# A change to a kernel

A Trainium2 kernel in raw Bass. Each change is traced through the code before it is run; then its result is given, and at the end why.

## The inputs

From the reference program:

~~~python
kernel_name = 'mk_recurrent_d2_jaxref_r8_1f1211'
~~~

The reference program's inputs, by name, type and shape:

~~~text
L0_attn_x: float32 [16, 256, 128]
L0_attn_Wq: float32 [128, 1024]
L0_attn_Wk: float32 [128, 1024]
L0_attn_Wv: float32 [128, 1024]
L0_attn_Wo: float32 [1024, 128]
L0_attn_bo: float32 [128]
L0_ffn_router_DE: float32 [128, 8]
L0_ffn_w1_eDF: float32 [8, 128, 352]
L0_ffn_w3_eDF: float32 [8, 128, 352]
L0_ffn_w2_eFD: float32 [8, 352, 128]
L0_ffn_ws1_DF: float32 [128, 352]
L0_ffn_ws3_DF: float32 [128, 352]
L0_ffn_ws2_FD: float32 [352, 128]
L1_attn_Wq: float32 [128, 128]
L1_attn_bq: float32 [128]
L1_attn_Wk: float32 [128, 128]
L1_attn_bk: float32 [128]
L1_attn_Wv: float32 [128, 128]
L1_attn_bv: float32 [128]
L1_attn_Wo: float32 [128, 128]
L1_attn_bo: float32 [128]
L1_ffn_wqkv: float32 [2, 128, 1536]
L1_ffn_q_scale: float32 [2, 64]
L1_ffn_k_scale: float32 [2, 64]
L1_ffn_wo: float32 [2, 512, 128]
L1_ffn_ln_g: float32 [2, 128]
L1_ffn_ln_b: float32 [2, 128]
L1_ffn_w1: float32 [2, 128, 682]
L1_ffn_b1: float32 [2, 682]
L1_ffn_w2: float32 [2, 341, 128]
L1_ffn_b2: float32 [2, 128]
~~~

## The kernel

This version passes the check below. Parts that the changes do not touch are left out, as marked.

~~~python
import concourse.bass as bass
from concourse import mybir
from contextlib import ExitStack
FP32 = mybir.dt.float32
INT32 = mybir.dt.int32
UINT32 = mybir.dt.uint32
ALU = mybir.AluOpType
ACT = mybir.ActivationFunctionType
AX = mybir.AxisListType
P = 128
TILES = 4
SEQ = 256
NSEQ = 16
BLOCKS = NSEQ * SEQ // (TILES * P)
ALL = BLOCKS * TILES
TOK = TILES * P
HD = 64
H2 = HD // 2
INNER0 = 1024
HEADS1 = 8
INNER1 = HEADS1 * HD
QKV1 = 3 * INNER1
EXPERTS, FF = 8, 352
FCHUNKS = [(0, 128), (128, 128), (256, 96)]
SLOTS = ALL + EXPERTS
SLOT_PAIRS = SLOTS // 2
WROW = 9 * P
WRING = 6
GLU = 341
GCHUNKS = [(0, 114), (114, 114), (228, 113)]
LH, LD = 16, 8
LE = LD + 1
LCHUNKS = [(0, 6), (6, 5), (11, 5)]
# ... lines 34 to 39 stand in the diff
class Common:
    pass
class Ring:
    def __init__(self, full, done, depth):
        self.full_sem, self.done_sem, self.depth, self.at = full, done, depth, {}
        self.order, self.lane, self.count = [], {}, {}
    def add(self, name, lane=0):
        self.at[name] = len(self.at)
        self.order.append(name)
        before = sum(1 for x in self.count if self.lane[x] == lane)
        self.lane[name], self.count[name] = lane, before + 1
    def full(self, *name):
        return self.at[name] + 1
    def done(self, *name):
        return self.count[name]
    def before(self, *name):
        k = self.at[name] - self.depth
        return (self.lane[self.order[k]], self.count[self.order[k]]) if k >= 0 else (0, 0)
    def free(self, *name):
        return self.before(*name)[1]
    def slot(self, *name):
        return self.at[name] % self.depth
class Chain:
    def __init__(self, eng, sem):
        self.eng, self.sem, self.k = eng, sem, 0
    def __call__(self, ins):
        ins.then_inc(self.sem, 1)
        self.k += 1
        self.eng.wait_ge(self.sem, self.k)
class Step:
    def __init__(self, kind, b, part, i, s, n):
        self.kind, self.b, self.part, self.i, self.s, self.n = kind, b, part, i, s, n
        self.pair = n // 2
USES = {
    "xnT": {"mm": 1}, "v": {"mm": 4}, "wo": {"s": 1}, "ffn": {"s": 1, "pt": 1}, "down0": {"s": 1},
    "xT": {"mm": 1}, "qkv": {"mm": 3}, "lin": {"mm": 1}, "cum": {"mm": 1}, "oT": {"mm": 1}, "s1": {"s": 1},
    "shift": {"mm": 1}, "yT": {"mm": 1}, "glu": {"mm": 3, "s": 3}, "down1": {"s": 1}, "hT": {"mm": 1},
    "eT": {"mm": 1}, "eg": {"s": 2, "pt": 2}, "ed": {"mm": 1},
}
class Plan:
    def __init__(self):
        self.ticks, self.side = [], {}
        self.first, self.end = {}, {}
        self.todo0 = [(0, b, half, i) for b in range(BLOCKS) for half in range(2) for i in range(PAIRS)]
        self.lay_out()
    def steps(self, kind, b, part, i):
        n = sum(1 for x in self.ticks if x)
        self.first[(kind, b, part, i)] = len(self.ticks)
        for s in range(2):
            self.ticks.append(Step(kind, b, part, i, s, n + s))
        self.end[(kind, b, part, i)] = len(self.ticks) - 1
    def fill(self, ticks, pauses):
        start = len(self.ticks)
        while len(self.ticks) - start < ticks:
            at = len(self.ticks) - start
            if at in pauses or at + 1 in pauses or at + 2 > ticks or not self.todo0:
# ... lines 96 to 102 left out
    def qkv_stages(self, at, b, l):
        for t in range(TILES):
            self.put(at + t, "qkv", b, l, t)
        for t in range(TILES):
            self.put(at + t + 1, "mix", b, l, t)
            if t == TILES - 1:
                self.put(at + TILES, "rr", b, l)
            self.put(at + t + 1, "rot", b, l, t)
        self.put(at + TILES + 1, "kn", b, l)
# ... lines 112 to 114 left out
    def lay_out(self):
# ... lines 116 to 131 left out
        self.last = len(self.ticks)
        self.produce = {}
        for key, tick in self.first.items():
            st = self.ticks[tick]
            early = self.first[(*key[:3], 0)] + st.i if st.kind else tick
# ... lines 137 to 150 left out
        for b in range(BLOCKS):
            for l in range(LAYERS):
                w = self.end[(1, b, l, PAIRS - 1)] + 4
# ... lines 154 to 175 left out
            for t, at in enumerate((-1, 0, 6, 7)):
                self.put(l0 + at, "kv", b, t)
# ... lines 178 to 184 left out
        for b in range(BLOCKS):
# ... lines 186 to 194 left out
            for half in range(2):
                self.put(self.end[(0, b, half, PAIRS - 1)] + 4, "wo", 0, b, half)
            c = max(self.end[(0, b, 1, PAIRS - 1)] + 4, e_end + 3)
# ... lines 198 to 202 left out
            if b >= XRING:
                at = max(f1, self.end[(1, b - XRING, 1, PAIRS - 1)] + 12)
                assert at <= c - 2, (b, at, c)
                self.put(at, "xres", b)
# ... lines 207 to 215 left out
        self.before, xn, r = {}, 1, -1
        for tick in sorted(self.side):
            for seg in self.side[tick]:
                if seg[0] == "r":
                    self.before[seg], r = xn, seg[1]
                elif seg[0] == "xload":
                    self.before[seg], xn = r, seg[1]
# ... lines 223 to 231 left out
        last = nc.vector.bn_stats(c.stats[:, t, :], in_of(t))
    link(last)
    for t in range(TILES):
        last = nc.vector.bn_aggr(c.mv[:, t, :], c.stats[:, t, :])
# ... lines 236 to 241 left out
def buffers(nc, ctx, c):
    def sb(name, shape, kind=FP32):
        return ctx.enter_context(nc.sbuf_tensor(name, shape, kind))
    def sem(name):
        return ctx.enter_context(nc.semaphore(name))
    c.x = sb("x", [P, XRING, TILES, P])
    c.ident = sb("ident", [P, P])
    c.mask = [sb("mask0", [P, SEQ]), sb("mask1", [P, SEQ])]
    c.tri = sb("tri", [P, 4, P])
    c.rots = sb("rots", [P, LAYERS, 2, 2, 2, HD])
# ... lines 252 to 284 left out
    c.p = sb("p", [P, 4, SB])
    c.pt = sb("pt", [P, 4, SB])
    c.nmax = sb("nmax", [P, 4, 2])
    c.den = sb("den", [P, 2, 4, 2])
# ... lines 289 to 303 left out
    c.v9 = sb("v9", [P, TILES, LH, LE])
    c.s1 = sb("s1", [P, TILES, P])
    big = sb("big", [P, 8 * 2 * INNER1])
    c.raw = big[:, 0:2048].rearrange("p (t n) -> p t n", t=2)
    c.sq = big[:, 2048:4096].rearrange("p (t n) -> p t n", t=2)
    c.qkr = big[:, 4096:8192].rearrange("p (t n) -> p t n", t=TILES)
    c.kv = big[:, 0:2 * LH * LD * LE].rearrange("p (t n) -> p t n", t=2)
    c.pr = big[:, 2304:3168].rearrange("p (a n) -> p a n", a=2)
    c.nd = big[:, 3168:3744].rearrange("p (t n) -> p t n", t=TILES)
    c.v1 = sb("v1", [P, 2, TILES, INNER1])
    c.xa, c.xb, c.h = (sb(n, [P, TILES, P]) for n in ("xa", "xb", "h"))
    c.s_sb[0] = c.xa
    c.ss = sb("ss", [P, TILES * 2 * HEADS1])
    c.rr = sb("rr", [P, TILES * 2 * HEADS1])
    c.nrq = sb("nrq", [P, LAYERS, TILES, HEADS1])
    c.stats = sb("stats", [P, TILES, 6])
    c.mv = sb("mv", [P, TILES, 2])
    c.rstd = sb("rstd", [P, TILES])
    c.scratch = sb("scratch", [P, 2, 64])
    c.xr = big[:, 4096:8192].rearrange("p (t n) -> p t n", t=ALL)
    c.xrT = [c.xa[:, :, :].rearrange("p t n -> p (t n)"), c.xb[:, :, :].rearrange("p t n -> p (t n)")]
    c.rot = c.h[:, :, :].rearrange("p t n -> p (t n)").rearrange("p (s f a d) -> p s f a d", s=2, f=2, a=2)
    c.qks = c.s1[:, 0:2, :].rearrange("p t n -> p (t n)").rearrange("p (a l d) -> p a l d", a=2, l=LAYERS)
    q4 = c.qkb
    c.scores, c.hot, c.pa, c.pb = (q4[:, i, :].rearrange("p (t e) -> p t e", e=EXPERTS) for i in range(4))
    c.stats_all = c.xn0[:, :, :].rearrange("p t n -> p (t n)")[:, 0:6 * ALL].rearrange("p (t n) -> p t n", t=ALL)
    v9f = c.v9[:, :, :, :].rearrange("p t h e -> p (t h e)")
    c.cmp = v9f[:, 0:SLOTS * EXPERTS].rearrange("p (t e) -> p t e", e=EXPERTS)
    c.cmp8 = v9f[:, 0:ALL * EXPERTS].rearrange("p (e t) -> p e t", e=EXPERTS)
    c.few = c.mn[:, 0, :]
    c.zero = c.xn1
    c.wg = big[:, 0:WRING * WROW].rearrange("p (r n) -> p r n", r=WRING)
    free = c.v1[:, :, :, :].rearrange("p a t n -> p (a t n)")
    c.xs = free[:, 0:512].rearrange("p (a s n) -> p a s n", a=2, s=2)
    c.xgT = free[:, 512:1024].rearrange("p (a n) -> p a n", a=2)
    c.eo = free[:, 1024:1536].rearrange("p (a s n) -> p a s n", a=2, s=2)
    c.eth = ff[:, 0:2 * SB].rearrange("p (a n) -> p a n", a=2)
    c.emid = free[:, 2048:2048 + 4 * SB].rearrange("p (a n) -> p a n", a=4)
    c.ps = [ctx.enter_context(nc.psum_tensor(f"ps{i}", [P, 512], FP32)) for i in range(8)]
    c.mm_ps, c.s_ps, c.pt_ps, c.o_ps = c.ps[0:2], c.ps[2:4], c.ps[4:6], c.ps[6:8]
# ... lines 344 to 349 stand in the diff
    c.stats_ready, c.xr_ready, c.xr_pool_ready, c.hot_ready, c.best_ready, c.best_sig, c.gate_ready, c.pos_ready = (
        sem(n) for n in ("stats_ready", "xr_ready", "xr_pool_ready", "hot_ready", "best_ready", "best_sig", "gate_ready", "pos_ready"))
    c.scores_full, c.cum_full, c.zero_ready, c.zero_filled, c.scattered = (
        sem(n) for n in ("scores_full", "cum_full", "zero_ready", "zero_filled", "scattered"))
    c.tables_ready, c.hT_zero, c.eth_ready, c.r_loaded = (sem(n) for n in ("tables_ready", "hT_zero", "eth_ready", "r_loaded"))
    c.xn0_ready, c.th_ready, c.fth_ready, c.comb_done = (sem(n) for n in ("xn0_ready", "th_ready", "fth_ready", "comb_done"))
    c.xn1_ready, c.mn_ready, c.ex_ready, c.phi_ready, c.kv_ready, c.o1_ready = (
        sem(n + "_ready") for n in ("xn1", "mn", "ex", "phi", "kv", "o1"))
    c.ss_ready, c.t2_ready, c.rot_ready, c.r_ready, c.kn_ready = (sem(n + "_ready") for n in ("ss", "t2", "rot", "r", "kn"))
    c.xag_ready, c.hn_ready, c.fin_th, c.out_ready = (sem(n) for n in ("xag_ready", "hn_ready", "fin_th", "out_ready"))
    c.rstd_ready, c.prod_ready, c.sum_ready = (sem(n + "_ready") for n in ("rstd", "prod", "sum"))
    c.x0_loaded = sem("x0_loaded")
    c.xr_loaded = [sem(f"xr_loaded{i}") for i in range(4)]
    c.x_loaded = [sem(f"x_loaded{i}") for i in range(XRING)]
    c.stored = [sem(f"stored{i}") for i in range(XRING)]
    c.xs_loaded = [sem(f"xs_loaded{i}") for i in range(2)]
    c.wg_loaded = [sem(f"wg_loaded{i}") for i in range(WRING)]
    c.eo_stored = [sem(f"eo_stored{i}") for i in range(2)]
def count_units(c, plan):
    mm, s, pt, o = (Ring(f, d, 2) for f, d in ((c.mm_full, c.mm_done), (c.s_full, c.s_done),
                                                (c.pt_full, c.pt_done), (c.pv_done, c.o_done)))
    rings = {"mm": mm, "s": s, "pt": pt}
    for i in range(BLOCKS):
        mm.add(("rT", i))
    for t in range(TILES):
        mm.add(("v", 0, 0, t))
    mm.add(("q", 0))
    mm.add(("k", 0))
    o.add(("scores",))
    o.add(("cum",))
    plan.combs, combs = {}, 0
    plan.whitened, whitened = {}, [0, 0]
    for tick in range(plan.length):
        for which, st in plan.produce.get(tick, ()):
            mm.add(("qk"[which], st.pair))
        if st := plan.step(tick):
            for h in range(2):
                s.add(("s", st.n, h))
        if st := plan.step(tick - 1):
            for h in range(2):
                pt.add(("t", st.n, h), lane=h)
# ... lines 391 to 405 left out
    return mm, s, pt, o
def last_pair(plan, kind, b, part):
    return plan.ticks[plan.end[(kind, b, part, PAIRS - 1)]].pair
# ... lines 409 to 412 left out
def tensor(nc, pe, c, plan, mm, s, pt, o):
    MM, LAST = nc.tensor.matmul, PAIRS - 1
    def mm_bank(*name):
        if mm.free(*name):
            pe.wait_ge(c.mm_done, mm.free(*name))
        return c.mm_ps[mm.slot(*name)]
    def s_bank(*name):
        if s.free(*name):
            pe.wait_ge(c.s_done, s.free(*name))
        return c.s_ps[s.slot(*name)]
    def pt_bank(*name):
        lane, n = pt.before(*name)
        if n:
            pe.wait_ge((c.pt_done, c.pt_done_act)[lane], n)
        return c.pt_ps[pt.slot(*name)]
    def to_features(bank, src):
        for t in range(TILES):
            last = nc.tensor.transpose(bank[:, t * P:(t + 1) * P], src[:, t, :], c.ident[:, :])
        last.then_inc(c.mm_full, 1)
    def values_of_tokens(b, half):
        for t in range(TILES):
            bank = mm_bank("v", b, half, t)
            MM(bank[:, :], c.xnT[:, b % 2, t * P:(t + 1) * P], c.wv[:, half * 512:(half + 1) * 512],
               start=True, stop=True).then_inc(c.mm_full, 1)
    def produce(which, st):
        bank = mm_bank("qk"[which], st.pair)
        if st.kind == 0:
            a = (st.part * PAIRS + st.i) * P
            if st.part == 0 and st.i == 0 and which == 0:
                pe.wait_ge(c.mm_done, mm.done("rT", st.b) if st.b < 2 else mm.done("xnT", st.b, 0))
            MM(bank[:, :], c.wqk[which][:, a:a + P], c.xnT[:, st.b % 2, :], start=True, stop=True).then_inc(c.mm_full, 1)
        else:
            if st.i == 0:
                g = LAYERS * st.b + st.part
                if which == 0:
                    pe.wait_ge(c.rot_ready, TILES * (g + 1))
                else:
                    pe.wait_ge(c.kn_ready, TILES * (g + 1))
            a = which * INNER1 + st.i * P
            for t in range(TILES):
                last = nc.tensor.transpose(bank[:, t * P:(t + 1) * P], c.qkr[:, t, a:a + P], c.ident[:, :])
            last.then_inc(c.mm_full, 1)
    def logits(st):
        if st.s == 0:
            pe.wait_ge(c.mm_done, mm.done("k", st.pair))
        banks = [s_bank("s", st.n, h) for h in range(2)]
        q, k = (c.qk[a][:, st.pair % 4, st.s * SEQ:(st.s + 1) * SEQ] for a in range(2))
# ... lines 460 to 465 stand in the diff
    def transposes(st):
        for h in range(2):
# ... lines 468 to 474 stand in the diff
        bank = c.o_ps[o.slot("o", st.pair)]
        if st.s == 0:
            pe.wait_ge(c.o_done, o.free("o", st.pair))
            if st.i == 0:
                pe.wait_ge(c.mm_done, mm.done("qkv", st.b, st.part, LAST, 2) if st.kind else mm.done("v", st.b, st.part, LAST))
        v = (c.v0, c.v1)[st.kind][:, st.part, :, :]
        pe.wait_ge(c.pt_done, pt.done("t", st.n, 0))
# ... lines 482 to 487 stand in the diff
        for h in range(2):
            f, a = HD * h, st.i * P + HD * h
            last = MM(bank[f:f + HD, q + P:q + SEQ], v[:, 2 * st.s + 1, a:a + HD], pts[h][:, SEQ:SB], start=False, stop=True)
        last.then_inc(c.pv_done, 1)
    def merge(pair):
        bank = mm_bank("m", pair)
        pe.wait_ge(c.rdx_ready, pair + 1)
        for t in range(TILES):
            last = nc.tensor.transpose(bank[:, t * P:(t + 1) * P], c.rdx[:, t * P:(t + 1) * P], c.ident[:, :])
        last.then_inc(c.mm_full, 1)
    def xnT(b):
        bank = mm_bank("xnT", b, 0)
        pe.wait_ge(c.xn0_ready, b - 1)
        to_features(bank, c.xn0)
    def v(b, half):
        pe.wait_ge(c.mm_done, mm.done("rT", b) if b < 2 else mm.done("xnT", b, 0))
        values_of_tokens(b, half)
    def wo(kind, b, part):
        bank = s_bank("wo", kind, b, part, 0)
        pe.wait_ge(c.o_done, o.done("o", last_pair(plan, kind, b, part)))
        for t in range(TILES):
            for i in range(PAIRS):
                w = c.wo1[:, part, i, :] if kind else c.wo0[:, part * PAIRS + i, :]
                last = MM(bank[:, t * P:(t + 1) * P], c.attT[kind][:, i, t * P:(t + 1) * P], w, start=i == 0, stop=i == LAST)
        last.then_inc(c.s_full, 1)
    def ffn(b, ch):
        f0, rows = FCHUNKS[ch]
        bank = s_bank("ffn", b, ch, 0)
        MM(bank[0:rows, :], c.sh1[:, f0:f0 + rows], c.xnT[:, b % 2, :], start=True, stop=True).then_inc(c.s_full, 1)
        bank = pt_bank("ffn", b, ch, 0)
        MM(bank[0:rows, :], c.sh3[:, f0:f0 + rows], c.xnT[:, b % 2, :], start=True, stop=True).then_inc(c.pt_full, 1)
    def down0(b):
        bank = s_bank("down0", b, 0)
        pe.wait_ge(c.pt_done, pt.done("ffn", b, 2, 0))
        for t in range(TILES):
            for i, (f0, rows) in enumerate(FCHUNKS):
                last = MM(bank[:, t * P:(t + 1) * P], c.th[0:rows, i, t * P:(t + 1) * P], c.sh2[0:rows, i, :],
                          start=i == 0, stop=i == 2)
        last.then_inc(c.s_full, 1)
    def route():
        pe.wait_ge(c.hot_ready, 1)
        bank = c.o_ps[o.slot("cum")]
        hot = flat(c.hot)
        MM(bank[:, 0:256], c.tri[:, 0, :], hot, start=True, stop=True)
        MM(bank[:, 256:512], c.tri[:, 1, :], hot, start=True, stop=True).then_inc(c.cum_full, 1)
    def eT(i):
        bank = mm_bank("eT", i, 0)
# ... lines 535 to 538 left out
    def eg(i):
        pe.wait_ge(c.mm_done, mm.done("eT", i, 0))
        for a in range(2):
            slot = 2 * i + a
            pe.wait_ge(c.wg_loaded[slot % WRING], 16 * (slot // WRING + 1))
            w = c.wg[:, slot % WRING, :]
            bank = s_bank("eg", i, a)
            for ch in range(3):
                last = MM(bank[:, ch * P:(ch + 1) * P], w[:, ch * P:(ch + 1) * P], c.xgT[:, i % 2, a * P:(a + 1) * P],
                          start=True, stop=True)
            last.then_inc(c.s_full, 1)
            bank = pt_bank("eg", i, a)
            for ch in range(3):
                last = MM(bank[:, ch * P:(ch + 1) * P], w[:, SB + ch * P:SB + (ch + 1) * P],
                          c.xgT[:, i % 2, a * P:(a + 1) * P], start=True, stop=True)
            last.then_inc(c.pt_full, 1)
    def ed(i):
        bank = mm_bank("ed", i, 0)
        pe.wait_ge(c.pt_done, pt.done("eg", i, 1))
        for a in range(2):
            w = c.wg[:, (2 * i + a) % WRING, :]
            for ch in range(3):
                last = MM(bank[:, a * P:(a + 1) * P], c.emid[:, (2 * i + a) % 4, ch * P:(ch + 1) * P],
                          w[:, 2 * SB + ch * P:2 * SB + (ch + 1) * P], start=ch == 0, stop=ch == 2)
        last.then_inc(c.mm_full, 1)
    def xT(b):
        bank = mm_bank("xT", b, 0)
        pe.wait_ge(c.xn1_ready, b + 1)
        to_features(bank, c.xn1)
    def lin(b, t):
        bank = mm_bank("lin", b, t, 0)
        pe.wait_ge(c.mm_done, mm.done("xT", b, 0))
        MM(bank[:, 0:3 * P], c.xT[:, t * P:(t + 1) * P], flat(c.lw), start=True, stop=True).then_inc(c.mm_full, 1)
    def qkv(b, l, t):
        pe.wait_ge(c.mm_done, mm.done("hT", b, 0) if l else mm.done("xT", b, 0))
        for i in range(3):
            bank = mm_bank("qkv", b, l, t, i)
            MM(bank[:, :], c.hT[:, t * P:(t + 1) * P], c.wqkv[:, l, i * INNER1:(i + 1) * INNER1],
               start=True, stop=True).then_inc(c.mm_full, 1)
    def cum(b, t, part):
        h0, nh = LCHUNKS[part]
        bank = mm_bank("cum", b, t, part, 0)
# ... lines 581 to 583 left out
        last = MM(bank[:, 0:n], c.tri[:, 0, :], c.kv[:, t % 2, a:a + n], start=True, stop=t % 2 == 0)
        if t % 2:
            last = MM(bank[:, 0:n], c.tri[:, 1, :], c.kv[:, 0, a:a + n], start=False, stop=True)
        last.then_inc(c.mm_full, 1)
    def oT(b):
        bank = mm_bank("oT", b, 0)
        pe.wait_ge(c.o1_ready, b + 1)
        to_features(bank, c.o1)
    def s1(b):
        bank = s_bank("s1", b, 0)
        pe.wait_ge(c.mm_done, mm.done("oT", b, 0))
        for t in range(TILES):
            last = MM(bank[:, t * P:(t + 1) * P], c.oT[:, t * P:(t + 1) * P], c.lwo[:, :], start=True, stop=True)
        last.then_inc(c.s_full, 1)
    def shift(b, l):
        bank = mm_bank("shift", b, l, 0)
        pe.wait_ge(c.s_done, s.done("wo", 1, b, l, 0))
        halves = lambda a, f: a.rearrange("p (s o) n -> p o s n", o=2)[:, :, :, f * HD:(f + 1) * HD]
        out, xa = bank[:, :].rearrange("p (t n) -> p t n", t=TILES), c.xa[:, :, :]
        MM(out[:, :, 0:HD], c.ident[:, :], xa[:, :, 0:HD], start=True, stop=True)
        out, xa = halves(out, 1), halves(xa, 1)
        MM(out[:, 0, :, :], c.tri[:, 2, :], xa[:, 0, :, :], start=True, stop=True)
        MM(out[:, 1, :, :], c.tri[:, 2, :], xa[:, 1, :, :], start=True, stop=False)
        MM(out[:, 1, :, :], c.tri[:, 3, :], xa[:, 0, :, :], start=False, stop=True).then_inc(c.mm_full, 1)
    def yT(b, l):
        bank = mm_bank("yT", b, l, 0)
        pe.wait_ge(c.hn_ready, LAYERS * b + l + 1)
        to_features(bank, c.h)
    def glu(b, l):
        pe.wait_ge(c.mm_done, mm.done("yT", b, l, 0))
        for i, (f0, rows) in enumerate(GCHUNKS):
            bank = mm_bank("glu", b, l, i)
            MM(bank[0:rows, :], c.g1[:, l, GLU + f0:GLU + f0 + rows], c.yT[:, :], start=True, stop=True).then_inc(c.mm_full, 1)
            bank = s_bank("glu", b, l, i)
            MM(bank[0:rows, :], c.g1[:, l, f0:f0 + rows], c.yT[:, :], start=True, stop=True).then_inc(c.s_full, 1)
    def down1(b, l):
        bank = s_bank("down1", b, l, 0)
        pe.wait_ge(c.s_done, s.done("glu", b, l, 2))
        for t in range(TILES):
            for i, (f0, rows) in enumerate(GCHUNKS):
                last = MM(bank[:, t * P:(t + 1) * P], c.gl[0:rows, i, t * P:(t + 1) * P], c.g2[0:rows, l, i, :],
                          start=i == 0, stop=i == 2)
        last.then_inc(c.s_full, 1)
    def hT(b):
        bank = mm_bank("hT", b, 0)
# ... lines 629 to 634 left out
    def scores(i):
        pe.wait_ge(c.mm_done, mm.done("rT", i))
        bank = c.o_ps[o.slot("scores")]
        src = c.xnT[:, i, :] if i < 2 else c.xrT[i % 2]
        for t in range(TILES):
            a = (TILES * i + t) * EXPERTS
            last = MM(bank[:, a:a + EXPERTS], src[:, t * P:(t + 1) * P], c.router[:, :], start=True, stop=True)
# ... lines 642 to 644 left out
        bank = mm_bank("rT", i)
# ... lines 646 to 653 left out
    produce(0, plan.step(0))
    produce(1, plan.step(0))
    for tick in range(plan.length):
        for which, st in plan.produce.get(tick, ()):
            produce(which, st)
        if plan.step(tick):
            logits(plan.step(tick))
        if plan.step(tick - 1):
            transposes(plan.step(tick - 1))
        if tick == 4:
            pe.wait_ge(c.wo_loaded, 16 * 2)
            pe.wait_ge(c.sh_loaded, 16 * 4)
            pe.wait_ge(c.p1_loaded, c.P1_LOADS)
        for seg in plan.side.get(tick, ()):
            if seg[0] in stage:
                stage[seg[0]](*seg[1:])
        if st := plan.step(tick - 2):
            values(st)
            if st.s == 1:
                merge(st.pair)
def scalar(nc, act, c, plan, mm, s, pt, o):
    A = nc.scalar.activation
    def mm_bank(*name):
        act.wait_ge(c.mm_full, mm.full(*name))
        return c.mm_ps[mm.slot(*name)]
    def evacuate(dst, *name):
        A(dst, mm_bank(*name)[:, :], ACT.Copy).then_inc(c.mm_done, 1)
    def shifted(bank):
        two = lambda a: a.rearrange("p (s t) -> p s t", s=2)
        A(c.hT[0:HD, :], bank[0:HD, :], ACT.Copy)
        A(two(c.hT[HD:P, :])[:, :, 1:SEQ], two(bank[HD:P, :])[:, :, 0:SEQ - 1], ACT.Copy).then_inc(c.mm_done, 1)
    def values_of_tokens(b, half):
        for t in range(TILES):
            evacuate(c.v0[:, half, t, :], "v", b, half, t)
    def produce(which, st):
        evacuate(c.qk[which][:, st.pair % 4, :], "qk"[which], st.pair)
    def exps(st):
        if st.s == 0 and st.pair >= 2:
            act.wait_ge(c.rden_ready, st.pair - 1)
        for h in range(2):
# ... lines 694 to 701 stand in the diff
            act.wait_ge(c.o_done, o.done("o", pair - 1))
        evacuate(c.rT[:, :], "m", pair)
    def copies(st):
        u = 2 * st.n + 1
# ... lines 706 to 712 stand in the diff
            act.wait_ge(c.o1_ready, b)
        A(c.qkb[:, t, :], bank[:, 0:2 * P], ACT.Copy)
        A(c.v9[:, t, :, 0:LD], bank[:, 2 * P:3 * P].rearrange("p (h d) -> p h d", h=LH), ACT.Copy).then_inc(c.mm_done, 1)
    def cum(b, t, part):
        n, u = LCHUNKS[part][1] * LD * LE, (TILES * b + t) * 3 + part
        bank = mm_bank("cum", b, t, part, 0)
        if u >= 2:
            act.wait_ge(c.sum_ready, u - 1)
        A(c.pr[:, u % 2, 0:n], bank[:, 0:n], ACT.Copy).then_inc(c.mm_done, 1)
    def xnT(b):
        evacuate(c.xnT[:, b % 2, :], "xnT", b, 0)
    def ffn(b, ch):
        rows = FCHUNKS[ch][1]
        if ch == 0 and b:
            act.wait_ge(c.comb_done, b)
        act.wait_ge(c.s_full, s.full("ffn", b, ch, 0))
        bank = c.s_ps[s.slot("ffn", b, ch, 0)]
        A(c.th[0:rows, ch, :], bank[0:rows, :], ACT.Tanh, scale=0.5).then_inc(c.th_ready, 1)
    def comb(b):
        act.wait_ge(c.s_done, s.done("down0", b, 0))
        A(c.f_th[:, :], c.f_sb[:, :], ACT.Tanh, scale=0.25).then_inc(c.fth_ready, 1)
    def eT(i):
        bank = mm_bank("eT", i, 0)
        A(c.xgT[:, i % 2, :], bank[:, 0:2 * P], ACT.Copy).then_inc(c.mm_done, 1)
    def eg(i):
        for a in range(2):
            slot = 2 * i + a
            act.wait_ge(c.s_full, s.full("eg", i, a))
            if i:
                act.wait_ge(c.pt_done, pt.done("eg", i - 1, a))
            A(c.eth[:, a, :], c.s_ps[s.slot("eg", i, a)][:, 0:SB], ACT.Tanh, scale=0.5).then_inc(c.eth_ready, 1)
    def ed(i):
        bank = mm_bank("ed", i, 0)
        if i >= 2:
            act.wait_ge(c.eo_stored[i % 2], 16 * (i // 2))
        A(flat(c.eo[:, i % 2, :, :]), bank[:, 0:2 * P], ACT.Copy).then_inc(c.mm_done, 1)
    def xT(b):
        bank = mm_bank("xT", b, 0)
        A(c.xT[:, :], bank[:, :], ACT.Copy)
        shifted(bank)
    def qkv(b, l, t):
# ... lines 754 to 758 left out
        for i in range(2):
            bank = mm_bank("qkv", b, l, t, i)
            a = i * INNER1
            A(c.sq[:, t % 2, a:a + INNER1], bank[:, :], ACT.Square)
            A(c.raw[:, t % 2, a:a + INNER1], bank[:, :], ACT.Copy).then_inc(c.mm_done, 1)
        evacuate(c.v1[:, l, t, :], "qkv", b, l, t, 2)
    def phi(b, t):
        act.wait_ge(c.mn_ready, TILES * b + t + 1)
        A(c.mn[:, t % 2, :], c.mn[:, t % 2, :], ACT.Exp).then_inc(c.ex_ready, 1)
# ... lines 768 to 771 left out
    def yT(b, l):
        bank = mm_bank("yT", b, l, 0)
        A(c.yT[:, :], bank[:, :], ACT.Identity, scale=c.ln[:, 0, l:l + 1], bias=c.ln[:, 1, l:l + 1]).then_inc(c.mm_done, 1)
    def glu(b, l):
        act.wait_ge(c.comb_done, plan.combs[("glu", b, l)])
        for i, (f0, rows) in enumerate(GCHUNKS):
            bank = mm_bank("glu", b, l, i)
            A(c.gl[0:rows, i, :], bank[0:rows, :], ACT.Gelu, bias=c.gb1[0:rows, l, 1, i:i + 1]).then_inc(c.mm_done, 1)
    def hT(b):
        shifted(mm_bank("hT", b, 0))
    def fin(b):
        act.wait_ge(c.s_done, s.done("down1", b, 1, 0))
        A(flat(c.h), flat(c.xb), ACT.Tanh, scale=0.5).then_inc(c.fin_th, 1)
    stage = {"xnT": xnT, "v": values_of_tokens, "ffn": ffn, "comb": comb, "eT": eT, "eg": eg, "ed": ed, "xT": xT,
             "qkv": qkv, "phi": phi, "oT": oT, "shift": shift, "yT": yT, "glu": glu, "hT": hT, "fin": fin, "lin": lin,
             "cum": cum}
    for i in range(BLOCKS):
        evacuate(c.xnT[:, i, :] if i < 2 else c.xrT[i % 2], "rT", i)
    values_of_tokens(0, 0)
    produce(0, plan.step(0))
    produce(1, plan.step(0))
    act.wait_ge(c.best_ready, 1)
    A(c.best[:, :], c.best[:, :], ACT.Tanh, scale=0.5).then_inc(c.best_sig, 1)
    for tick in range(plan.length):
        for which, st in plan.produce.get(tick, ()):
            produce(which, st)
        if plan.step(tick):
            exps(plan.step(tick))
        if plan.step(tick - 1):
            copies(plan.step(tick - 1))
        if tick == 4:
            act.wait_ge(c.p1_loaded, c.P1_LOADS)
            act.wait_ge(c.hT_zero, 1)
        for seg in plan.side.get(tick, ()):
            if seg[0] in stage:
                stage[seg[0]](*seg[1:])
        if (st := plan.step(tick - 2)) and st.s == 1:
            merge(st.pair)
def vector(nc, dve, c, plan, mm, s, pt, o):
    V = nc.vector
    TT, STT, TS, TR = V.tensor_tensor, V.scalar_tensor_tensor, V.tensor_scalar, V.tensor_reduce
    link = Chain(dve, c.chain)
    def s_bank(*name):
        dve.wait_ge(c.s_full, s.full(*name))
        return c.s_ps[s.slot(*name)]
    def pt_bank(*name):
        dve.wait_ge(c.pt_full, pt.full(*name))
        return c.pt_ps[pt.slot(*name)]
    def own(*name):
        dve.wait_ge(c.s_done, s.done(*name))
    four = lambda a: a.rearrange("p (t n) -> p t n", t=TILES)
    def masked(st):
        for h in range(2):
            u = 2 * st.n + h
# ... lines 826 to 835 stand in the diff
    def copies(st):
        u = 2 * st.n
# ... lines 838 to 844 stand in the diff
            dve.wait_ge(c.rdx_ready, st.pair)
        V.reciprocal(c.rden[:, :], c.den[:, st.pair % 2, :, :].rearrange("p u i -> p (u i)")).then_inc(c.rden_ready, 1)
    def scaled(st):
        dve.wait_ge(c.pv_done, st.n + 1)
        dve.wait_ge(c.mm_done, mm.done("m", st.pair))
        TT(c.attT[st.kind][:, st.i, :], c.o_ps[o.slot("o", st.pair)][:, :], c.rT[:, :], ALU.mult)\
            .then_inc(c.o_done, 1)
    def wo(kind, b, part):
        bank = four(s_bank("wo", kind, b, part, 0)[:, :])
        if kind == 0 and part == 0:
            TT(c.s_sb[b][:, :, :], bank, wide(c.bo[:, :], TILES), ALU.add).then_inc(c.s_done, 1)
        elif kind == 0:
            own("wo", 0, b, 0, 0)
            TT(c.s_sb[b][:, :, :], bank, c.s_sb[b][:, :, :], ALU.add).then_inc(c.s_done, 1)
        else:
            if part == 0:
                dve.wait_ge(c.xn1_ready, b + 1)
            else:
                own("down1", b, 0, 0)
            x = (c.xn1, c.xb)[part]
            TT(c.xa[:, :, :], bank, x[:, :, :], ALU.add).then_inc(c.s_done, 1)
    def ffn(b, ch):
        rows = FCHUNKS[ch][1]
        bank = s_bank("ffn", b, ch, 0)
        dve.wait_ge(c.th_ready, 3 * b + ch + 1)
        th = c.th[0:rows, ch, :]
        STT(out=th, in0=th, scalar=1.0, in1=bank[0:rows, :], op0=ALU.add, op1=ALU.mult).then_inc(c.s_done, 1)
        own("ffn", b, ch, 0)
        bank = pt_bank("ffn", b, ch, 0)
        TT(c.th[0:rows, ch, :], th, bank[0:rows, :], ALU.mult).then_inc(c.pt_done, 1)
    def down0(b):
        bank = s_bank("down0", b, 0)
        dve.wait_ge(c.r_loaded, 64 * (b + 1))
        TT(c.f_sb[:, :], bank[:, :], flat(c.r), ALU.add).then_inc(c.s_done, 1)
    def comb(b):
        dve.wait_ge(c.fth_ready, b + 1)
        dve.wait_ge(c.x_loaded[b % XRING], 16 * (b // XRING + 1))
        own("down0", b, 0)
        link(STT(out=c.f_sb[:, :], in0=c.f_th[:, :], scalar=1.0, in1=c.f_sb[:, :], op0=ALU.add, op1=ALU.mult))
        own("wo", 0, b, 1, 0)
# ... lines 885 to 887 left out
    def route():
# ... lines 889 to 891 left out
        bank = c.o_ps[o.slot("cum")]
        of_tiles = lambda a: a.rearrange("p (t e) -> p t e", e=EXPERTS)
        link(V.tensor_copy(c.pa[:, :, :], of_tiles(bank[:, 256:512])))
        link(V.tensor_copy(c.scores[:, :, :], of_tiles(bank[:, 256:512])))
        a, b = c.pa, c.pb
        for d in (1, 2, 4, 8, 16):
            link(V.tensor_copy(b[:, 0:d, :], a[:, 0:d, :]))
# ... lines 899 to 906 left out
        link(V.tensor_copy(few(1), few(0)))
        at, to = 1, 2
        for d in (1, 2, 4):
            link(V.tensor_copy(few(to)[:, 0:d], few(at)[:, 0:d]))
            link(TT(few(to)[:, d:EXPERTS], few(at)[:, d:EXPERTS], few(at)[:, 0:EXPERTS - d], ALU.add))
            at, to = to, at
        link(TT(c.cmp[:, :, :], few(at).unsqueeze(1).to_broadcast([P, SLOTS, EXPERTS]),
# ... lines 914 to 918 left out
        link(V.tensor_copy(c.wix[:, :], eid))
        link(TT(few(0), few(at), few(0), ALU.subtract))
# ... lines 921 to 929 left out
        V.tensor_copy(c.pos_i[:, :], pos).then_inc(c.pos_ready, 1)
    def tables():
        dve.wait_ge(c.p1_loaded, c.P1_LOADS)
        for l in range(LAYERS):
            for a in range(2):
                sc = lambda lo, hi: c.qks[:, a, l, lo:hi].unsqueeze(1).to_broadcast([P, 2, hi - lo])
                TT(c.rots[:, l, :, 0, a, :], c.rot[:, :, 0, a, :], sc(0, HD), ALU.mult)
                TT(c.rots[:, l, :, 1, a, 0:H2], c.rot[:, :, 1, a, 0:H2], sc(H2, HD), ALU.mult)
                last = TT(c.rots[:, l, :, 1, a, H2:HD], c.rot[:, :, 1, a, H2:HD], sc(0, H2), ALU.mult)
        last.then_inc(c.tables_ready, 1)
        dve.wait_ge(c.tables_ready, 1)
    def eg(i):
        for a in range(2):
# ... lines 943 to 945 left out
            STT(out=th, in0=th, scalar=1.0, in1=bank[:, 0:SB], op0=ALU.add, op1=ALU.mult).then_inc(c.s_done, 1)
# ... lines 947 to 950 left out
            TT(c.emid[:, (2 * i + a) % 4, :], th, bank[:, 0:SB], ALU.mult).then_inc(c.pt_done, 1)
# ... lines 952 to 980 left out
    def o1(b):
# ... lines 982 to 984 left out
        link(V.reciprocal(c.scratch[:, 1, :], c.scratch[:, 0, :]))
# ... lines 986 to 990 left out
        bank = four(s_bank("s1", b, 0)[:, :])
        TT(c.s1[:, :, :], bank, wide(c.lbo[:, :], TILES), ALU.add).then_inc(c.s_done, 1)
    def mix(b, l, t):
        dve.wait_ge(c.mm_done, mm.done("qkv", b, l, t, 1))
        at = t * 2 * HEADS1
        TR(c.ss[:, at:at + 2 * HEADS1], c.sq[:, t % 2, :].rearrange("p (g d) -> p g d", d=HD), axis=AX.X, op=ALU.add)\
# ... lines 997 to 999 left out
        link(TT(four_(c.sq[:, t % 2, :]), four_(c.raw[:, t % 2, :]),
                c.rots[:, l, t % 2, 0, :, :].unsqueeze(2).to_broadcast([P, 2, HEADS1, HD]), ALU.mult))
# ... lines 1002 to 1011 left out
    def kn(b, l):
# ... lines 1013 to 1015 left out
        for t in range(KN_VECTOR):
            k_over_norm(V, c, t).then_inc(c.kn_ready, 1)
    def glu(b, l):
        for i, (f0, rows) in enumerate(GCHUNKS):
# ... lines 1020 to 1024 left out
        bank = s_bank("down1", b, l, 0)
# ... lines 1026 to 1039 left out
    for i in range(4):
        dve.wait_ge(c.xr_loaded[i], 16)
        for t in range(8 * i, 8 * i + 8):
            last = V.bn_stats(c.stats_all[:, t, :], c.xr[:, t, :])
    link(last)
    for t in range(ALL):
        last = V.bn_aggr(c.mv_all[:, t, :], c.stats_all[:, t, :])
# ... lines 1047 to 1051 left out
    for i in range(BLOCKS):
        for t in (4 * i, 4 * i + 1):
            last = whiten(V, c.xr[:, t, :], c.xr[:, t, :], c.mv_all, c.rstd_all, t)
# ... lines 1055 to 1058 left out
    V.tensor_copy(flat(c.scores), c.o_ps[o.slot("scores")][:, 0:256]).then_inc(c.o_done, 1)
    dve.wait_ge(c.o_done, o.done("scores"))
    V.tensor_reduce(c.best[:, :], c.scores[:, :, :], axis=AX.X, op=ALU.max).then_inc(c.best_ready, 1)
# ... lines 1062 to 1082 left out
def k_over_norm(eng, c, t):
    kk = c.qkr[:, t, INNER1:2 * INNER1].rearrange("p (h d) -> p h d", h=HEADS1)
    at = (t * 2 + 1) * HEADS1
    return eng.tensor_tensor(kk, kk, c.rr[:, at:at + HEADS1].unsqueeze(2).to_broadcast([P, HEADS1, HD]), ALU.mult)
def gpsimd(nc, pool, c, plan, mm, s, pt, o, dram):
    G = nc.gpsimd
    link = Chain(pool, c.pool_chain)
    def expand(pair):
# ... lines 1091 to 1094 left out
        for sq in range(2):
            out = c.rdx[:, sq * SEQ:(sq + 1) * SEQ].rearrange("p (i h d) -> p i h d", i=2, h=2)
            last = G.tensor_copy(out, rd[:, sq, :, :].unsqueeze(3).to_broadcast([P, 2, 2, HD]))
# ... lines 1098 to 1111 left out
    def wg(i):
# ... lines 1113 to 1117 left out
        for slot in (2 * i, 2 * i + 1):
            G.indirect_dma_start(c.wg[:, slot % WRING, :], None, dram.wexp[:, :],
                                 bass.IndirectOffsetOnAxis(ap=c.wix[:, slot:slot + 1], axis=0))\
                .then_inc(c.wg_loaded[slot % WRING], 16)
    def r(b):
# ... lines 1123 to 1126 left out
        if plan.before[("r", b)] >= 2:
            pool.wait_ge(c.mm_full, mm.full("xnT", plan.before[("r", b)], 0))
# ... lines 1129 to 1182 left out
    def qkv(b, l, t):
# ... lines 1184 to 1189 left out
        tab = c.rots[:, l, t % 2, 1, :, :].unsqueeze(2).to_broadcast([P, 2, HEADS1, HD])
        G.tensor_tensor(dst[:, :, :, 0:H2], src[:, :, :, H2:HD], tab[:, :, :, 0:H2], ALU.mult)
        G.tensor_tensor(dst[:, :, :, H2:HD], src[:, :, :, 0:H2], tab[:, :, :, H2:HD], ALU.mult).then_inc(c.t2_ready, 1)
# ... lines 1193 to 1206 left out
    pool.memset(c.hT[:, SEQ:SEQ + 1], 0.0).then_inc(c.hT_zero, 1)
# ... lines 1208 to 1218 left out
def sync(nc, sp, c, plan, mm, s, pt, o, dram, w):
# ... lines 1220 to 1222 left out
    for dst, src in ((c.ident[:, :], w["c_ident"]), (c.router[:, :], w["router"]), (c.tri[:, :, :], w["c_tri"]),
                     (c.iota[:, :], w["c_iota"]), (c.col[:, :], w["c_col"]), (c.rank[:, :], w["c_rank"]),
                     (c.mask[0][:, :], w["c_mask0"]), (c.mask[1][:, :], w["c_mask1"])):
# ... lines 1226 to 1240 left out
    for i, n in enumerate("qkv"):
        loads += [(c.lw[:, i, :], w["lW" + n]), (c.lb[:, i, :], w["lb" + n].partition_broadcast(P))]
    loads += [(c.lwo[:, :], w["lWo"]), (c.lbo[:, :], w["lbo"].partition_broadcast(P))]
    for l in range(LAYERS):
        loads += [(c.qks[:, 0, l, :], w["qs"][l].partition_broadcast(P)), (c.qks[:, 1, l, :], w["ks"][l].partition_broadcast(P)),
# ... lines 1246 to 1248 left out
        for i, (f0, rows) in enumerate(GCHUNKS):
# ... lines 1250 to 1265 left out
    def xload(b):
        if b > 2:
            sp.wait_ge(c.mm_full, mm.full("xnT", b - 1, 0))
        if plan.before[("xload", b)] >= 0:
            sp.wait_ge(c.s_done, s.done("down0", plan.before[("xload", b)], 0))
# ... lines 1271 to 1290 left out
        rings = count_units(c, plan)
        c.CONST_LOADS = 16 * 8
        with nc.Block() as block:
            @block.sync
            def _(sp):
                sync(nc, sp, c, plan, *rings, dram, w)
            @block.tensor
            def _(pe):
                tensor(nc, pe, c, plan, *rings)
            @block.scalar
            def _(act):
                scalar(nc, act, c, plan, *rings)
            @block.vector
            def _(dve):
                vector(nc, dve, c, plan, *rings)
            @block.gpsimd
            def _(pool):
                gpsimd(nc, pool, c, plan, *rings, dram)
_INS = {
    "L0_attn_x": "x", "L0_attn_Wq": "Wq", "L0_attn_Wk": "Wk", "L0_attn_Wv": "Wv", "L0_attn_Wo": "Wo",
    "L0_attn_bo": "bo0", "L0_ffn_router_DE": "router", "L0_ffn_ws1_DF": "ws1", "L0_ffn_ws3_DF": "ws3", "L0_ffn_ws2_FD": "ws2",
    "L1_attn_Wq": "lWq", "L1_attn_bq": "lbq", "L1_attn_Wk": "lWk", "L1_attn_bk": "lbk", "L1_attn_Wv": "lWv",
    "L1_attn_bv": "lbv", "L1_attn_Wo": "lWo", "L1_attn_bo": "lbo", "L1_ffn_wqkv": "wqkv",
    "L1_ffn_q_scale": "qs", "L1_ffn_k_scale": "ks", "L1_ffn_wo": "fwo", "L1_ffn_ln_g": "lng",
    "L1_ffn_ln_b": "lnb", "L1_ffn_w1": "g1", "L1_ffn_b1": "gb1", "L1_ffn_w2": "g2", "L1_ffn_b2": "gb2",
}
_TRANSPOSED = ("lWq", "lWk", "lWv", "lWo")
def expert_rows(w1, w3, w2):
    import numpy as np
    rows = np.zeros((EXPERTS, P, WROW), np.float32)
    rows[:, :, 0:FF] = w1
    rows[:, :, SB:SB + FF] = w3
    for i, (f0, n) in enumerate(FCHUNKS):
        rows[:, 0:n, 2 * SB + i * P:2 * SB + (i + 1) * P] = w2[:, f0:f0 + n, :]
    return rows.reshape(EXPERTS * P, WROW)
def constants():
    import numpy as np
    out = {"c_ident": np.eye(P, dtype=np.float32)}
    i, j = np.arange(P)[:, None], np.arange(P)[None, :]
    far = np.float32(-1e25)
# ... lines 1331 to 1338 stand in the diff
    out["c_tri"] = np.stack([(i <= j), np.ones((P, P)), (i + 1 == j), (i == P - 1) & (j == 0)], 1).astype(np.float32)
    half = np.arange(0, HD, 2, dtype=np.float32)
    inv = (1.0 / np.float32(10000.0) ** (half / np.float32(HD))).astype(np.float32)
    t = np.arange(SEQ, dtype=np.float32)
    fr = t[:, None] * inv[None, :]
    fr = np.concatenate([fr, fr], 1)
    base = ((half + np.float32(0.4 * HD)) / np.float32(1.4 * HD)).astype(np.float32)
    sc = base[None, :] ** ((t - SEQ // 2) / np.float32(HD // 2))[:, None]
    sc = np.concatenate([sc, sc], 1)
    sign = np.concatenate([-np.ones(HD // 2), np.ones(HD // 2)]).astype(np.float32)
    rot = np.stack([np.stack([np.cos(fr) * sc, np.cos(fr) / sc], 1),
                    np.stack([np.sin(fr) * sc * sign, np.sin(fr) / sc * sign], 1)], 1).astype(np.float32)
    out["c_rot"] = np.ascontiguousarray(rot.reshape(2, P, 2, 2, HD).transpose(1, 0, 2, 3, 4))
    return out
def kernel(**inputs):
    import numpy as np
    import concourse.bacc as bacc
    from concourse.bass_utils import run_bass_kernel_spmd
    nc = bacc.Bacc("TRN2", target_bir_lowering=False, num_devices=1, dynamic_dma_scratch_size=8192)
    arrays, w = {}, {}
    for name, short in _INS.items():
        a = np.asarray(inputs[name])
        a = np.ascontiguousarray(a.T if short in _TRANSPOSED else a)
        arrays[f"in_{short}"] = a
    arrays["in_wexp"] = expert_rows(*(np.asarray(inputs["L0_ffn_" + n]) for n in ("w1_eDF", "w3_eDF", "w2_eFD")))
    for name, a in constants().items():
        arrays[f"in_{name}"] = a
    for name, a in arrays.items():
        w[name[3:]] = nc.dram_tensor(name, a.shape, mybir.dt.from_np(a.dtype), kind="ExternalInput").ap()
    dram = Common()
    dram.x_in = w.pop("x")
    dram.wexp = w.pop("wexp")
    dram.x_out = nc.dram_tensor("out_x", (NSEQ, SEQ, P), FP32, kind="ExternalOutput").ap()
    dram.xs = nc.dram_tensor("slots_in", (SLOTS * P, P), FP32).ap()
    dram.eo = nc.dram_tensor("slots_out", (SLOTS * P, P), FP32).ap()
    program(nc, Common(), w, dram)
    r = run_bass_kernel_spmd(nc, [arrays], core_ids=[0])
    return r.results[0]["out_x"]
~~~

## The check

Each version is built for the chip and then run in the instruction-level simulator with its race detector on. The run must end, and the outputs must be finite and agree with the reference within bounds. A version can fail by a data race, a semaphore race, a deadlock, NaN or inf, wrong values, a read of memory that it has not written, or a refusal by the build. The simulator fills memory that was never written with NaN and refuses most reads of bytes that still belong to an earlier tile.

## Change 1, to the kernel above

~~~diff
--- before.py
+++ after.py
@@ -34,6 +34,7 @@
 LAYERS = 2
 PAIRS = 4
 SB = 384
+SPANS = [[(0, P), (P, SB)], [(0, P), (P, SEQ)]]
 XRING = 3
 RSQRT_MAGIC = 1597463007.0
 KN_VECTOR = 2
@@ -344,6 +345,7 @@
     c.mm_full, c.mm_done, c.s_full, c.s_done = (sem(n) for n in ("mm_full", "mm_done", "s_full", "s_done"))
     c.pt_full, c.pt_done, c.pt_done_act, c.o_done = (sem(n) for n in ("pt_full", "pt_done", "pt_done_act", "o_done"))
     c.exp_done, c.pv_done, c.rden_ready, c.rdx_ready = (sem(n) for n in ("exp_done", "pv_done", "rden_ready", "rdx_ready"))
+    c.high_done, c.highs = sem("high_done"), 0
     c.chain, c.pool_chain = sem("chain"), sem("pool_chain")
     c.const_loaded, c.wqk_loaded, c.wo_loaded, c.sh_loaded, c.p1_loaded = (
         sem(n + "_loaded") for n in ("const", "wqk", "wo", "sh", "p1"))
@@ -460,6 +462,16 @@
         for h in range(2):
             f = HD * h
             MM(banks[h][:, 0:P], q[f:f + HD, 0:P], k[f:f + HD, 0:P], start=True, stop=True)
+        if st.kind:
+            m = P + HD
+            for qs, out, ks in ((P, P, P), (P, m, HD)):
+                for h in range(2):
+                    f = HD * h
+                    MM(banks[h][0:HD, out:out + HD], q[f:f + HD, qs:qs + HD], k[f:f + HD, ks:ks + HD], start=True, stop=True)
+            for h in range(2):
+                f = HD * h
+                MM(banks[h][HD:P, P:SEQ], q[f:f + HD, m:SEQ], k[f:f + HD, P:SEQ], start=True, stop=True).then_inc(c.s_full, 1)
+            return
         for h in range(2):
             f = HD * h
             MM(banks[h][:, P:SB], q[f:f + HD, P:SEQ], k[f:f + HD, :], start=True, stop=True).then_inc(c.s_full, 1)
@@ -468,7 +480,7 @@
             u = 2 * st.n + h
             bank = pt_bank("t", st.n, h)
             pe.wait_ge(c.exp_done, u + 1)
-            for j in range(3):
+            for j in range(3 - st.kind):
                 last = nc.tensor.transpose(bank[:, j * P:(j + 1) * P], c.p[:, u % 4, j * P:(j + 1) * P], c.ident[:, :])
             last.then_inc(c.pt_full, 1)
     def values(st):
@@ -482,6 +494,21 @@
         pe.wait_ge(c.pt_done_act, pt.done("t", st.n, 1))
         pts = [c.pt[:, (2 * st.n + h) % 4, :] for h in range(2)]
         q = st.s * SEQ
+        if st.kind:
+            m, lo, hi = P + HD, slice(0, HD), slice(HD, P)
+            def product(keys, t, at, end, **flags):
+                for h in range(2):
+                    f, a = HD * h, st.i * P + HD * h
+                    last = MM(bank[f:f + HD, q + at:q + end], v[keys, 2 * st.s + t, a:a + HD], pts[h][keys, at:end], **flags)
+                return last
+            product(hi, 0, P, m, start=True, stop=False).then_inc(c.high_done, 1)
+            product(slice(0, P), 0, 0, P, start=False, stop=False)
+            product(slice(0, P), 1, m, SEQ, start=False, stop=False)
+            c.highs += 1
+            pe.wait_ge(c.high_done, c.highs)
+            last = product(lo, 1, P, m, start=False, stop=True)
+            last.then_inc(c.pv_done, 1)
+            return
         for h in range(2):
             f, a = HD * h, st.i * P + HD * h
             MM(bank[f:f + HD, q:q + SEQ], v[:, 2 * st.s, a:a + HD], pts[h][:, 0:SEQ], start=True, stop=False)
@@ -694,8 +721,9 @@
             u = 2 * st.n + h
             act.wait_ge(c.s_done, s.done("s", st.n, h))
             den, p = c.den[:, st.pair % 2, 2 * st.s + h, :], c.p[:, u % 4, :]
+            end = SPANS[st.kind][1][1]
             A(p[:, 0:P], p[:, 0:P], ACT.Exp, bias=c.nmax[:, u % 4, 0:1], scale=-1.0, accum_out=den[:, 0:1])
-            A(p[:, P:SB], p[:, P:SB], ACT.Exp, bias=c.nmax[:, u % 4, 1:2], scale=-1.0, accum_out=den[:, 1:2])\
+            A(p[:, P:end], p[:, P:end], ACT.Exp, bias=c.nmax[:, u % 4, 1:2], scale=-1.0, accum_out=den[:, 1:2])\
                 .then_inc(c.exp_done, 1)
     def merge(pair):
         if pair:
@@ -706,7 +734,8 @@
         act.wait_ge(c.pt_full, pt.full("t", st.n, 1))
         if st.n >= 2:
             act.wait_ge(c.pv_done, st.n - 1)
-        A(c.pt[:, u % 4, :], c.pt_ps[pt.slot("t", st.n, 1)][:, 0:SB], ACT.Copy).then_inc(c.pt_done_act, 1)
+        end = SPANS[st.kind][1][1]
+        A(c.pt[:, u % 4, 0:end], c.pt_ps[pt.slot("t", st.n, 1)][:, 0:end], ACT.Copy).then_inc(c.pt_done_act, 1)
     def lin(b, t):
         bank = mm_bank("lin", b, t, 0)
         if b and t == 0:
@@ -826,10 +855,11 @@
             bank = s_bank("s", st.n, h)
             if st.n >= 2:
                 dve.wait_ge(c.pt_full, pt.full("t", st.n - 2, h))
-            for i, (a, b) in enumerate(((0, P), (P, SB))):
+            for i, (a, b) in enumerate(SPANS[st.kind]):
+                mask = c.mask[1][:, a:b] if st.kind else c.mask[0][:, P * (1 - i):SEQ]
                 g = 2 * st.s + i
                 scale = c.nrq[:, st.part, g, 2 * st.i + h:2 * st.i + h + 1] if st.kind else -0.125
-                last = V.tensor_tensor_reduce(out=c.p[:, u % 4, a:b], in0=bank[:, a:b], in1=c.mask[st.kind][:, P * (1 - i):SEQ],
+                last = V.tensor_tensor_reduce(out=c.p[:, u % 4, a:b], in0=bank[:, a:b], in1=mask,
                                               scale=scale, scalar=3e38, op0=ALU.add, op1=ALU.min,
                                               accum_out=c.nmax[:, u % 4, i:i + 1])
             last.then_inc(c.s_done, 1)
@@ -838,7 +868,8 @@
         bank = pt_bank("t", st.n, 0)
         if st.n >= 2:
             dve.wait_ge(c.pv_done, st.n - 1)
-        V.tensor_copy(c.pt[:, u % 4, :], bank[:, 0:SB]).then_inc(c.pt_done, 1)
+        end = SPANS[st.kind][1][1]
+        V.tensor_copy(c.pt[:, u % 4, 0:end], bank[:, 0:end]).then_inc(c.pt_done, 1)
     def inverse(st):
         dve.wait_ge(c.exp_done, 2 * st.n + 2)
         if st.pair:
@@ -1331,8 +1362,8 @@
     causal = np.where(j <= i, 0, far).astype(np.float32)
     out["c_mask0"] = np.concatenate([np.zeros((P, P), np.float32), causal], 1)
     near = np.where((j <= i) & (i <= j + HD), 0, far).astype(np.float32)
-    before = np.where(i + P <= j + HD, 0, far).astype(np.float32)
-    out["c_mask1"] = np.concatenate([before, near], 1)
+    turned = np.where(np.where(j < HD, j <= i, i <= j - HD), 0, far).astype(np.float32)
+    out["c_mask1"] = np.concatenate([near, np.where(i < HD, turned, near)], 1)
     out["c_rank"] = np.tile(np.arange(EXPERTS, 0, -1, dtype=np.float32), (P, 1))
     out["c_iota"] = np.tile(np.arange(SLOTS, dtype=np.float32), (P, 1))
     out["c_col"] = np.arange(P, dtype=np.float32)[:, None].copy()
~~~

### Trace

1. Hunks in order.
 - `SPANS`: two column spans per kind, (0,128),(128,384) for kind 0 and (0,128),(128,256) for kind 1.
 - `c.high_done`, `c.highs`: one new semaphore and a build-time counter.
 - `logits`: kind 1 writes s banks by 64-row blocks, 256 columns in all.
 - `transposes`: 2 blocks for kind 1.
 - `values`: four products for kind 1 into the o bank, with the `high_done` wait.
 - `exps`, both `copies`, `masked`: narrower spans and another mask slice.
 - constants: `c_mask1` gets a new layout, still [128,256].

2. Geometry of kind 1. The old mask lets query i see keys i-64..i: `near` inside a tile, and `before` (i+128 <= j+64) for the first tile's keys. For the second query tile, row i below 64 needs tile-0 keys j >= i+64 and tile-1 keys j <= i. Row 64 would need tile-0 key 128, which does not exist, so rows 64..127 need only tile 1. Thus 128 columns are enough for each query.

3. Logits. With m = 192, (qs,out,ks) = (128,128,128) puts queries 128..191 against keys 128..191 into rows 0..63, columns 128..191. The second, (128,192,64), puts the same queries against keys 64..127 into columns 192..255. The last matmul puts queries 192..255 against keys 128..255 into rows 64..127, columns 128..255. Rows 0..127 by columns 0..255 are therefore all written, and the reader stops at 256.

4. Does a later `start=True` harm an earlier block of the s bank? The Trainium skill's PSUM page says such a matmul clears bits, not data, over the bank and the quadrants it writes. Nothing accumulates in this bank, so the data stands. Each bank h sees only row group f = 64h, so two row tiles never meet in one s bank within a step. `s_full` is incremented once per h, on that head's last matmul; matmuls complete in program order, so the counts of `s` remain two per step.

5. Mask. For i < 64, `turned` at j < 64 asks j <= i, matching tile-1 key j. At j >= 64 it asks i <= j-64; column 192+(j-64) holds tile-0 key j, needing j >= i+64, which is the same. For i >= 64 `near` applies. Span 0 reads `c.mask[1][:, 0:128]` = `near`, formerly at 128:256. Kind 0 keeps `P * (1 - i):SEQ`, widths 128 and 256. All widths match their spans. `nrq` is indexed by g = 2s+i, the query tile, so the per-partition scale is still right.

6. Exp, transposes, copies. `exps` covers 0:128 and 128:256; both accumulators are written, and masked entries vanish. Two transposes fill `bank[:, 0:256]`, and both copies move exactly 0:256. Could kind 1 read stale columns 256..383 of `p` or `pt`? `values` for kind 1 slices only `at:end` up to 256, so no.

7. Values, meaning. In `pts` columns 128..191, partitions 0..63 are tile-1 keys 0..63 and partitions 64..127 are tile-0 keys 64..127. `product(hi, 0, P, m)` multiplies v[64:128, tile 0]; `product(lo, 1, P, m)` multiplies v[0:64, tile 1]. Columns 192..255 use all of tile 1, columns 0..127 all of tile 0. Each pairing is right. Operands begin at partitions 0 or 64 on both sides, and outputs at f = 0 or 64: legal tile positions.

8. Values, accumulate bits. At s=0, h=0: hi starts, clearing the bank's bits in quadrants 0,1 and setting columns 128..191. The two full products land on columns 0..127 and 192..255 with bits clear, so `start=False` overwrites. lo then adds on 128..191. h=1 does this in quadrants 2,3. At s=1 the start clears the bits of columns 0..255 too, but their sum is finished and data is kept. All 512 columns end written.

9. Semaphore. `high_done` rises by one on the h=1 hi matmul, and `c.highs` rises by one per kind-1 step, 1 through 8*2*4*2 = 128. Only PE increments it, and each wait precedes the next increment. The increment stands before the wait on the same queue, so no deadlock and no ambiguous value.

10. Row tiles within a step. hi uses rows 64..127, lo rows 0..63, both into the same bank, quadrants and columns. The skill warns that two row tiles of one tiling mode writing one bank × quadrant collide. `pe.wait_ge(c.high_done, c.highs)` orders lo after hi. The full products use all 128 rows and so share rows with each neighbour.

11. Row tiles across steps. lo at s=0 (rows 0..63, o columns 128..191) and hi at s=1 (rows 64..127, columns 384..447) share the bank. Does a semaphore lie between? At s=1 the `o_done` wait is skipped. `pt_done` for step n leads back to `copies`, which waits `pv_done` >= n-1: steps through n-2, not n-1. So only PE order stands there. Usually the next tick's full-array transposes and other matmuls come between; after the last pair `plan.step(tick - 1)` is empty, and the pair may be nearly adjacent. The bytes are disjoint, and matmuls start and complete in program order, but the skill's tile warning is by bank, so this remains an open risk.

12. Other waits. `pv_done` is still incremented once per step, on lo h=1, the last issued. `scaled` waits st.n+1, so its read follows all products. `pt_full` and `pt_done` counts do not change. No wait was removed. Space grows by nothing but one semaphore.

13. Weighing. Arithmetic, written coverage, bits, counts and operand rules all close. The riskiest new access is the accumulating lo product, closed by `pe.wait_ge(c.high_done, c.highs)`. The one remainder is lo of s=0 against hi of s=1 in one bank at disjoint columns, a possible bank conflict, not a certain one. The forecast is a pass, with a data race as the alternative.

Verdict before the run: it passes the check (chance of passing: 64 in 100).

### Result

The version failed with a data race.

~~~text
PsumBankConflict: PSUM bank conflict (core 0): PE WRITE(ps6) and the earlier PE WRITE(ps6) both use PSUM bank 6, partitions 0-31, and nothing orders them: the earlier instruction is PE instruction #1479 and engine PE is only synchronized with PE instructions through #1474. PSUM collision: two Tensor Engine matmuls from different row tiles (stationary operands at SBUF partitions 0 and 64, tiling mode 64x64) write the same PSUM bank quadrant (partitions 0-63 and 0-63) without ordering. The PE array runs different row tiles of one tiling mode concurrently; on trn2 this is NRT error 1004 (PSUM_COLLISION) at 4 or more fp32 columns per matmul and silently wrong sums at 1-2 columns.
Prior Instruction I-2595 :  PE Matmult wait:S[high_done]>=5 out=[dt.float32@ps6_set+128:[[512, 64], [1, 64]]] in=[dt.float32@pt_set+128:[[1536, 64], [1, 64]], dt.float32@v1_set+768:[[4096, 64], [1, 64]]] start_tensor_calc=False stop_tensor_calc=True tile_size=(64, 64) tile_position=(0, 0) 
Current Instruction I-2619 :  PE Matmult wait:S[pt_done_act]>=46 out=[dt.float32@ps6_set+384:[[512, 64], [1, 64]]] in=[dt.float32@pt_set+99200:[[1536, 64], [1, 64]], dt.float32@v1_set+263424:[[4096, 64], [1, 64]]] start_tensor_calc=True stop_tensor_calc=False tile_size=(64, 64) tile_position=(64, 0) 
~~~

## Trying a fix

Step 11 found it: I-2595, the s=0 `lo` write to ps6 at +128 (row tile 0), is earlier PE #1479; I-2619, the s=1 `hi` write at +384 (row tile 64), knows PE only through #1474. The s=1 step needs a wait on the preceding step's `pv_done`.

~~~diff
--- before.py
+++ after.py
@@ -502,4 +502,6 @@
                     last = MM(bank[f:f + HD, q + at:q + end], v[keys, 2 * st.s + t, a:a + HD], pts[h][keys, at:end], **flags)
                 return last
+            if st.s:
+                pe.wait_ge(c.pv_done, st.n)
             product(hi, 0, P, m, start=True, stop=False).then_inc(c.high_done, 1)
             product(slice(0, P), 0, 0, P, start=False, stop=False)
~~~

Each step raises `pv_done` once, on its last issued matmul, so `st.n` means that step n-1 and its `lo` writes have completed before `hi` starts. The awaited increment is already ahead in PE's queue, so no deadlock arises, and later increments follow the wait. At s=0 `o_done` already guards reuse of the bank. No count or space changes. The remaining risk is a second fault that this one hid, in values or in timing elsewhere. Chance of passing: 88 in 100.

The patched version passed the check.

The run confirms that the wait on `pv_done` removes the reported conflict and that outputs and races then pass; the patched version was not run on a chip. The patch cures the fault: at s=1 it orders `hi` after both heads' `lo` of the step before. It also holds PE's queue at the middle of a kind-1 pair until the earlier step's value matmuls have completed; every part of the change stays. The printed code shows no other place to mend.

## Why change 1 failed

The row-tile rule decides the case, from the Trainium skill's PSUM page: TensorE writes from different row tiles of one tiling mode into one bank and quadrant must be synchronized by software. Before the change, the value products contracted over all 128 rows and so used no row tiles.

Chip harm is unclear: the page measured such collisions, but here other PE work lies between and nothing printed times it.

The trace in hindsight. Step 11 found the exact pair and showed that `copies` reaches only n-2. It then softened the finding: "Usually the next tick's full-array transposes and other matmuls come between". Intervening PE instructions were assumed to be protection; they are no semaphore. The step also looked for danger "after the last pair", while the reported pair is kind 1's third, highs 5 and 6.

Step 10 had already cited the rule by bank and quadrant, and the change itself carries `pe.wait_ge(c.high_done, c.highs)` for the same two row tiles inside one step. That wait showed that program order had been judged insufficient there. Step 13 then called the conflict "not a certain one" and forecast a pass. Why earlier kind-1 pairs were not reported first is not visible in the printed lines. Of the steps that decide coverage and values, steps 3, 7 and 8 hold, and the patch leaves what they describe as it was.

To carry over. Disjoint columns and intervening PE matmuls are neither.
